# A change to a kernel

A Trainium2 kernel in raw Bass. Each change is traced through the code before it is run; then its result is given, and at the end why.

## The inputs

From the reference program:

~~~python
kernel_name = 'mk_vit_tower_postln_d1_tok_img768_r4_0d0924'
~~~

The reference program's inputs, by name, type and shape:

~~~text
x: float32 [64, 3, 96, 96]
L0_tok_w: float32 [192, 3, 16, 16]
L0_tok_b: float32 [192]
L0_attn_ln_w: float32 [192]
L0_attn_ln_b: float32 [192]
L0_attn_mf_in_w: float32 [768, 192]
L0_attn_mf_conv_w: float32 [384, 4]
L0_attn_mf_conv_b: float32 [384]
L0_attn_mf_xproj_w: float32 [44, 384]
L0_attn_mf_dt_w: float32 [384, 12]
L0_attn_mf_dt_b: float32 [384]
L0_attn_mf_A_log: float32 [384, 16]
L0_attn_mf_D: float32 [384]
L0_attn_mf_out_w: float32 [192, 384]
L0_attn_mb_in_w: float32 [768, 192]
L0_attn_mb_conv_w: float32 [384, 4]
L0_attn_mb_conv_b: float32 [384]
L0_attn_mb_xproj_w: float32 [44, 384]
L0_attn_mb_dt_w: float32 [384, 12]
L0_attn_mb_dt_b: float32 [384]
L0_attn_mb_A_log: float32 [384, 16]
L0_attn_mb_D: float32 [384]
L0_attn_mb_out_w: float32 [192, 384]
L0_attn_proj_w: float32 [192, 384]
L0_attn_proj_b: float32 [192]
L0_ffn_phi: float32 [192, 64, 1]
L0_ffn_scale: float32 [1]
L0_ffn_w1: float32 [64, 192, 768]
L0_ffn_b1: float32 [64, 768]
L0_ffn_w2: float32 [64, 768, 192]
L0_ffn_b2: float32 [64, 192]
~~~

## The kernel

This version passes the check below. Parts that the changes do not touch are left out, as marked.

~~~python
import concourse.bass as bass
from concourse import mybir
from contextlib import ExitStack
F32 = mybir.dt.float32
ALU = mybir.AluOpType
ACT = mybir.ActivationFunctionType
AX = mybir.AxisListType
IMAGES, COLORS, SIDE, PATCH = 64, 3, 96, 16
GRID = SIDE // PATCH
M = GRID * GRID
T = IMAGES * M
D = 192
DH = D // 2
# ... lines 14 to 17 left out
NSEG = 4
SEG = T // NSEG
SEG_IMAGES = IMAGES // NSEG
SEG_PAIRS = SEG_IMAGES // 2
PAIR = 2 * M
PAIRS = IMAGES // 2
BLOCKS = [(0, 128), (128, 128), (256, 128), (384, 128), (512, 64)]
KC = COLORS * PATCH * PATCH // 128
EXPERTS, HID = 64, 768
HC = HID // 128
QMAX = 127.0
ROUND = 12582912.0
BANK = 512
class Tally:
    def __init__(self, sem):
        self.sem, self.n, self.base, self.per = sem, 0, 0, 0
# ... lines 34 to 39 left out
    def add(self, instruction, count=1):
        instruction.then_inc(self.sem, count)
        self.n += count
        return self.n + self.base
    def settle(self, engine, instruction):
# ... lines 45 to 51 stand in the diff
def after(count):
    return count + 1
def allocate(nc, stack, buffers, shapes):
    for name, shape in shapes.items():
        buffers[name] = stack.enter_context(nc.sbuf_tensor(name, shape, F32))[:]
def semaphores(nc, mem, stack, names):
    return [mem.started[name] if name in STARTED else stack.enter_context(nc.semaphore(name)) for name in names.split()]
def bank(mem, k, cols=BANK, rows=128, off=0):
    return mem.psum[0:rows, k * BANK + off:k * BANK + off + cols]
PART = SEG // 2
def halves(mem, k, rows=128):
    return mem.psum[0:rows, k * BANK:(k + 2) * BANK].rearrange("p (a t) -> p a t", a=2)[:, :, 0:PART]
def in_halves(tile):
    return tile.rearrange("p (a t) -> p a t", a=2)
def weights_stage(nc, mem, w):
    with ExitStack() as stack:
        (loaded_tok, loaded, ident_steps, chain_sem, turned, copied, ready_tok, prod, acted) = semaphores(
            nc, mem, stack, "w_loaded_tok w_loaded w_ident w_chain w_turned w_copied w_ready_tok w_prod w_acted")
        loads = []
        def col(v, n, p):
            return v.rearrange("(n p) -> p n", p=p)
        loads.append((mem.w_bias, w["tok_b"].rearrange("(a n) -> a n", a=1).broadcast_to([PAIR, D])))
        loads.append((mem.proj_bias, w["proj_b"].rearrange("(a n) -> a n", a=1).broadcast_to([PAIR, D])))
        loads.append((mem.ln_w, col(w["ln_w"], 2, DH)))
        loads.append((mem.ln_b, col(w["ln_b"], 2, DH)))
        loads.append((mem.proj_raw, w["proj_w"].rearrange("(n p) m -> p n m", p=DH)))
# ... lines 78 to 84 stand in the diff
            loads.append((mem.dtw_raw[:, d], w[pre + "dt_w"].rearrange("(n p) m -> p n m", p=128)))
            loads.append((mem.out_raw[:, d], w[pre + "out_w"].rearrange("(n p) m -> p n m", p=DH)))
            loads.append((mem.conv_w[:, d], w[pre + "conv_w"].rearrange("(n p) m -> p n m", p=128)))
            loads.append((mem.a_log[:, d], w[pre + "A_log"].rearrange("(n p) m -> p n m", p=128)))
# ... lines 89 to 91 left out
        ident = mem.ident
        fills = []
# ... lines 94 to 99 left out
        for d in range(2):
# ... lines 101 to 105 left out
                          128, CH * XD, mem.xproj_wT[:, d].rearrange("p c m -> p (c m)"), XD))
            fills.append(("t", [(c * 128, mem.dtw_raw[:, d, c, :]) for c in range(CH)], DR, DI, mem.dt_wT[:, d], 128))
        for q in range(0, 4, 2):
            group = [((i * 2 + o) * DH, mem.proj_raw[:, o, (q + i) * DH:(q + i + 1) * DH]) for i in range(2) for o in range(2)]
# ... lines 110 to 117 stand in the diff
                fills.append(("p", (d, c), 128, D, mem.mix_wT[:, d, c, :], None))
        RING = 6
        with nc.Block() as block:
            @block.sync
            def _(sp):
                sp.dma_start(mem.tok_raw[:], w["tok_w"].rearrange("(n p) c h v -> p n (c h v)", p=DH)).then_inc(loaded_tok, 16)
                for dst, src in loads[0::2]:
                    sp.dma_start(dst, src, allow_slow_non_contiguous=True).then_inc(loaded, 16)
            @block.gpsimd
            def _(pool):
                step = Tally(ident_steps)
                step.settle(pool, nc.gpsimd.memset(ident[:], 0.0))
                step.add(nc.gpsimd.affine_select(out=ident[:], in_=ident[:], compare_op=ALU.not_equal, fill=1.0,
                                                 base=0, pattern=[[-1, 128]], channel_multiplier=1))
            @block.scalar
            def _(act):
                for dst, src in loads[1::2]:
                    act.dma_start(dst, src, allow_slow_non_contiguous=True).then_inc(loaded, 16)
                act.wait_ge(loaded, 16 * len(loads))
                nc.scalar.activation(mem.a_neg[:], mem.a_log[:], ACT.Exp).then_inc(acted, 1)
                act.wait_ge(prod, 1)
                nc.scalar.activation(mem.phi_n2[:], bank(mem, 6, EXPERTS, DH), ACT.Sqrt).then_inc(acted, 1)
            @block.vector
            def _(ve):
                chain = Tally(chain_sem)
                nc.vector.memset(mem.ones[:], 1.0).then_inc(copied, 1)
                ve.wait_ge(loaded_tok, 16)
# ... lines 145 to 148 left out
                for o in range(2):
                    nc.vector.tensor_scalar(mem.tokq[:, o], mem.tok_raw[:, o], mem.wq_inv[:, o:o + 1], ROUND,
                                            ALU.mult, ALU.add).then_inc(chain_sem, 1)
                    chain.n += 1
                ve.wait_ge(chain_sem, chain.n)
                for o in range(2):
                    nc.vector.tensor_scalar(mem.tok_raw[:, o], mem.tokq[:, o], ROUND, QMAX,
                                            ALU.subtract, ALU.min).then_inc(chain_sem, 1)
                    chain.n += 1
                ve.wait_ge(chain_sem, chain.n)
                for o in range(2):
                    nc.vector.tensor_scalar(mem.tokq[:, o], mem.tok_raw[:, o], -QMAX - 1.0, mem.wq_scale[:, o:o + 1],
                                            ALU.max, ALU.mult).then_inc(ready_tok, 1)
                for k, (kind, group, rows, width, dst, _) in enumerate(fills):
                    ve.wait_ge(turned, k + 1)
                    src = bank(mem, k % RING, width, rows)
                    if len(dst.shape) == 3:
                        src = src.rearrange("p (a b) -> p a b", a=dst.shape[1])
                    nc.vector.tensor_copy(dst, src).then_inc(copied, 1)
                ve.wait_ge(loaded, 16 * len(loads))
                chain.settle(ve, nc.vector.tensor_tensor(mem.phi_sq[:], mem.phi[:], mem.phi[:], ALU.mult))
                nc.vector.memset(mem.ones_col[:], 1.0).then_inc(ready_tok, 1)
                ve.wait_ge(acted, 2)
# ... lines 172 to 178 left out
            def _(pe):
                pe.wait_ge(ident_steps, 2)
                pe.wait_ge(ready_tok, 2)
                for k, (kind, group, rows, width, dst, srows) in enumerate(fills):
                    if k == n_tok_fills:
                        pe.wait_ge(loaded, 16 * len(loads))
                    if k >= RING:
                        pe.wait_ge(copied, k - RING + 2)
# ... lines 187 to 190 left out
                    else:
                        if group == (0, 0):
                            pe.wait_ge(copied, n_turns + 1)
# ... lines 194 to 197 left out
                    last.then_inc(turned, 1)
                pe.wait_ge(ready_tok, 3)
# ... lines 200 to 203 left out
def patch_loads(sp, mem, x, group, loaded):
    for color in range(COLORS):
        src = x[group * SEG_IMAGES:(group + 1) * SEG_IMAGES, color].rearrange("b (g k) v -> b g (k v)", k=PATCH)
        sp.dma_start(mem.rows[group % 2][:, color], src).then_inc(loaded[group % 2], 16)
def patch_stage(nc, mem, x, loaded):
    FILLS, RING = 12, 6
    PRODUCTS = SEG_PAIRS // 2
    with ExitStack() as stack:
        sorted_out, turned, act_free, dve_free, product, product_free = semaphores(
# ... lines 213 to 215 left out
        def pixels_out(q, f):
            kc, part = f // 2, f % 2
# ... lines 218 to 220 left out
        with nc.Block() as block:
            @block.sync
            def _(sp):
                for group in range(2, NSEG):
                    sp.wait_ge(sorted_out, COLORS * (group - 1))
                    patch_loads(sp, mem, x, group, loaded)
            @block.gpsimd
            def _(pool):
                with pool.Fori(0, NSEG // 2) as two:
                    for q in range(2):
                        pool.wait_ge(loaded[q], two * 48 + 48)
                        pool.wait_ge(turned, after(two * (2 * FILLS)))
                        stand_alone(pool, mem)
                        for color in range(COLORS):
                            src = mem.rows[q][:, color].rearrange("p (k v w) -> p k v w", v=GRID, w=PATCH)
                            dst = mem.patches[q][:, color].rearrange("p v (k w) -> p k v w", w=PATCH)
                            nc.gpsimd.tensor_copy(dst, src).then_inc(sorted_out, 1)
            @block.tensor
            def _(pe):
                with pe.Fori(0, NSEG // 2) as two:
                    for q in range(2):
                        group = two * 2 + q
                        pe.wait_ge(sorted_out, group * COLORS + COLORS)
                        for f in range(FILLS):
# ... lines 245 to 248 left out
                            kc, part = f // 2, f % 2
# ... lines 250 to 255 left out
                        for e in range(PRODUCTS):
                            pe.wait_ge(product_free, group * PRODUCTS + (e + 1))
                            for i in range(2):
                                pair = 2 * e + i
# ... lines 260 to 265 left out
            def _(act):
                act.sem_inc(act_free, 3)
                with act.Fori(0, NSEG // 2) as two:
                    for q in range(2):
                        group = two * 2 + q
                        for f in range(0, FILLS, 2):
                            act.wait_ge(turned, after(group * FILLS + (f + 1)))
                            nc.scalar.activation(pixels_out(q, f), fill_in(f), ACT.Copy).then_inc(act_free, 1)
# ... lines 274 to 293 left out
def quantise_stage(nc, mem):
    with ExitStack() as stack:
        chain_sem, top, spread, var_ready, std_ready, normed, turned, moved, kept = semaphores(
# ... lines 297 to 337 left out
            def _(pool):
                pool.wait_ge(chain_sem, 4)
                with pool.Fori(0, NSEG) as s:
                    pool.wait_ge(normed, s * S8 + S8)
                    stand_alone(pool, mem)
                    h = mem.h[:, bass.ds(s * S8, S8), :]
                    nc.gpsimd.tensor_tensor(h, h, mem.half_bias[:].unsqueeze(1).broadcast_to([PAIR, S8, D]),
                                            ALU.add).then_inc(kept, 1)
            @block.scalar
            def _(act):
                with act.Fori(0, NSEG) as s:
                    act.wait_ge(var_ready, s + 1)
                    nc.scalar.activation(mem.rstd[:], mem.rstd[:], ACT.Sqrt).then_inc(std_ready, 1)
                    for f in range(4):
                        half, part = f // 2, f % 2
                        act.wait_ge(turned, after(s * 4 + (f + 1)))
                        nc.scalar.activation(mem.hT[:, half, bass.ds(s * SEG + part * 288, 288)], bank(mem, 2 + f, 288, DH),
                                             ACT.Identity, bias=mem.ln_b[:, half:half + 1],
                                             scale=mem.ln_w[:, half:half + 1]).then_inc(moved, 1)
# ... lines 357 to 380 left out
            def _(pe):
                with pe.Fori(0, NSEG) as s:
                    for c in range(CH):
                        pe.wait_ge(free, after(s * CH + c))
                        for part in range(2):
                            for half in range(2):
                                last = nc.tensor.matmul(tile(c)[:, part],
                                                        mem.in_wT[:, d, half, c * 128:(c + 1) * 128],
                                                        mem.hT[:, half, bass.ds(s * SEG + part * PART, PART)],
                                                        start=half == 0, stop=half == 1)
                        last.then_inc(projected, 1)
            @block.scalar
            def _(act):
                with act.Fori(0, NSEG) as s:
                    for c in range(CH):
                        act.wait_ge(projected, s * CH + (c + 1))
                        stand_alone(act, mem)
                        nc.scalar.activation(in_halves(mem.u[:, c, bass.ds(s * SEG, SEG)]), tile(c), ACT.Identity,
                                             bias=mem.conv_b[:, d, c:c + 1], scale=mem.conv_w[:, d, c, 3:4]).then_inc(started, 1)
                    for c in range(CH):
                        u = mem.u[:, c, bass.ds(s * SEG, SEG)]
                        act.wait_ge(tapped, s * (6 * CH) + 6 * (c + 1))
                        stand_alone(act, mem)
                        nc.scalar.activation(u, u, ACT.Silu).then_inc(activated, 1)
# ... lines 405 to 460 left out
            def _(sp):
                with sp.Fori(0, NSEG) as s:
                    sp.wait_ge(xd_kept, s + 1)
                    sp.dma_start(mem.c_dram[d, :, bass.ds(s * SEG, SEG)], mem.xd[DR + NS:XD, :]).then_inc(c_out, 16)
                sp.wait_ge(c_out, after(16 * NSEG))
# ... lines 466 to 554 left out
            def _(sp):
                def state(s, n, p):
                    sp.wait_ge(z_made, after(s * OUTS + (n * CH + 3 if not is_static(n, 0) else 0)))
                    src = mem.c_dram[d, bass.ds(n, 1), bass.ds(s * SEG, SEG)]
                    sp.dma_start(mem.c_all[p][:], src.broadcast_to([128, SEG])).then_inc(c_loaded[p], 16)
                with sp.Fori(0, NSEG) as s:
                    each_state(sp, s, state)
# ... lines 562 to 669 left out
OUT_BLOCK = [0, 1, 2, 4, 3, 0, 1, 2, 3, 4, 0, 1, 2, 3, 4]
def gate_stage(nc, mem, d):
    with ExitStack() as stack:
# ... lines 673 to 677 left out
        with nc.Block() as block:
            @block.tensor
            def _(pe):
                with pe.Fori(0, NSEG) as s:
# ... lines 682 to 698 left out
                    for e in range(OUTS):
                        pe.wait_ge(out_kept, s * OUTS + (e + 1))
                        for i in range(2):
                            pair = 2 * e + i
# ... lines 703 to 708 left out
            def _(act):
                with act.Fori(0, NSEG) as s:
                    for c in range(CH):
                        act.wait_ge(z_made, s * CH + (c + 1))
                        act.wait_ge(gated, after(s * CH))
                        nc.scalar.activation(in_halves(mem.silu_z[c][:]), z_psum[c % 2], ACT.Silu).then_inc(z_gated, 1)
# ... lines 715 to 733 left out
def layernorm_steps(nc, mem, ve, chain, s, var_ready, std_ready):
    stand_alone(ve, mem)
    for i in range(SEG_PAIRS):
        row = mem.h[:, bass.ds(s * SEG_PAIRS + i, 1), :].rearrange("p a m -> p (a m)")
# ... lines 738 to 741 left out
        last = nc.vector.bn_aggr(mem.moments[:, i, :], mem.stats[:, i, :])
# ... lines 743 to 746 left out
def route_stage(nc, mem):
    P8 = SEG_PAIRS
    STEPS = P8 + 2 + P8 + 4 + 10
    with ExitStack() as stack:
# ... lines 751 to 758 left out
        with nc.Block() as block:
            @block.vector
            def _(ve):
# ... lines 762 to 765 left out
                with ve.Fori(0, NSEG) as s:
# ... lines 767 to 769 left out
                    for i in range(P8):
                        row = mem.h[:, bass.ds(s * P8 + i, 1), :].rearrange("p a m -> p (a m)")
# ... lines 772 to 780 left out
                    for i in range(P8):
                        row = mem.h[:, bass.ds(s * P8 + i, 1), :].rearrange("p a m -> p (a m)")
# ... lines 783 to 806 left out
                    for i in range(2):
                        nc.vector.tensor_scalar(mem.d_pair[:, :, i, :], bank(mem, 3, P8 * EXPERTS, PAIR).rearrange("p (a n) -> p a n", a=P8),
                                                mem.mask[:, i:i + 1], None, ALU.mult).then_inc(d_masked, 1)
# ... lines 810 to 813 left out
                    for f in range(4):
                        half, part = f // 2, f % 2
                        ve.wait_ge(mixed, after(s * 4 + (f + 1)))
                        dst = mem.xs[:, half].rearrange("p n b -> p b n")[:, bass.ds(s * SEG_IMAGES + part * 8, 8), :]
                        nc.vector.tensor_copy(dst, bank(mem, 4 + f % 2, BANK, DH).rearrange("p (b n) -> p b n", n=EXPERTS)).then_inc(mixed_kept, 1)
# ... lines 819 to 822 left out
            def _(act):
                with act.Fori(0, NSEG) as s:
                    act.wait_ge(var_ready, s + 1)
                    nc.scalar.activation(mem.rstd[:], mem.rstd[:], ACT.Sqrt).then_inc(std_ready, 1)
                    act.wait_ge(sq_ready, s + 1)
                    nc.scalar.activation(mem.norm[:], mem.norm[:], ACT.Sqrt).then_inc(root_ready, 1)
                    for f in range(4):
                        half, part = f // 2, f % 2
                        act.wait_ge(xn_turned, s * 4 + (f + 1))
                        nc.scalar.activation(mem.xnT[:, half, part * 288:(part + 1) * 288], bank(mem, 4 + f, 288, DH),
                                             ACT.Copy).then_inc(xn_kept, 1)
                    act.wait_ge(logits_made, s + 1)
                    nc.scalar.activation(mem.lT[:], logits_psum, ACT.Copy).then_inc(logits_kept, 1)
# ... lines 836 to 839 left out
                    for f in range(2):
                        act.wait_ge(c_turned, after(s * 2 + (f + 1)))
                        stand_alone(act, mem)
                        nc.scalar.activation(mem.cT[:, bass.ds(s * P8 + 4 * f, 4), :],
                                             bank(mem, 6 + f, 4 * PAIR).rearrange("p (a t) -> p a t", a=4), ACT.Copy).then_inc(c_kept, 1)
            @block.tensor
            def _(pe):
                with pe.Fori(0, NSEG) as s:
                    pe.wait_ge(xn_ready, s + 1)
                    for f in range(4):
                        half, part = f // 2, f % 2
# ... lines 851 to 878 left out
                    for f in range(4):
                        half, part = f // 2, f % 2
                        if f >= 2:
                            pe.wait_ge(mixed_kept, after(s * 4 + (f - 1)))
                        for i in range(4):
                            pair = part * 4 + i
# ... lines 885 to 888 left out
                    for f in range(2):
                        for i in range(4):
                            last = nc.tensor.transpose(bank(mem, 6 + f, PAIR, 128, i * PAIR),
                                                       mem.c_pair[:, 4 * f + i].rearrange("p i n -> p (i n)"),
# ... lines 893 to 1044 stand in the diff
                        nc.vector.tensor_scalar(row, row, mem.moments[:, i, 0:1], mem.rstd[:, i:i + 1],
                                                ALU.subtract, ALU.mult).then_inc(final, 1)
                chain.end(NSEG)
            @block.sync
            def _(sp):
                with sp.Fori(0, NSEG) as s:
                    sp.wait_ge(final, s * P8 + P8)
                    sp.dma_start(out[bass.ds(s * P8, P8)].rearrange("a p m -> p a m"), mem.h[:, bass.ds(s * P8, P8), :]).then_inc(sent, 16)
                sp.wait_ge(sent, 16 * NSEG)
def build(nc, w, out):
    buffers = {}
# ... lines 1056 to 1065 stand in the diff
        buffers["started"] = {name: stack.enter_context(nc.semaphore(name)) for name in STARTED}
        mixer = stack.enter_context(ExitStack())
        allocate(nc, mixer, buffers, {
            "in_wT": [DH, 2, 2, 2 * DI], "mix_wT": [128, 2, CH, D], "xproj_wT": [128, 2, CH, XD], "dt_wT": [DR, 2, DI],
            "conv_w": [128, 2, CH, 4], "conv_b": [128, 2, CH], "dt_b": [128, 2, CH], "d_skip": [128, 2, CH],
            "a_neg": [128, 2, CH, NS], "ln_w": [DH, 2], "ln_b": [DH, 2],
        })
        with ExitStack() as early:
# ... lines 1074 to 1080 stand in the diff
                "patches0": [96, COLORS, GRID, PATCH * PATCH], "patches1": [96, COLORS, GRID, PATCH * PATCH],
                "pixT0": [128, KC, SEG], "pixT1": [128, KC, SEG],
            })
            for x in ("rows", "patches", "pixT"):
                buffers[x] = [buffers[f"{x}{i}"] for i in range(2)]
# ... lines 1086 to 1094 left out
        with ExitStack() as during:
# ... lines 1096 to 1098 left out
            for x, n in (("decay", CH), ("state", CH), ("z", CH), ("c_all", 2), ("in_blk", 2)):
                buffers[x] = [buffers[f"{x}{c}"] for c in range(n)]
        with ExitStack() as gating:
            allocate(nc, gating, buffers, {**{f"{x}{c}": [128, SEG] for x in ("silu_z", "gated") for c in range(CH)},
                                      "y_stage": [128, 15 * 128]})
# ... lines 1104 to 1110 stand in the diff
        with ExitStack() as routing:
            allocate(nc, routing, buffers, {
                "sq": [PAIR, SEG_PAIRS, D], "norm": [PAIR, SEG_PAIRS], "xn": [PAIR, SEG_PAIRS, D], "xnT": [DH, 2, SEG],
# ... lines 1114 to 1131 stand in the diff
            def _(sp):
                for group in range(2):
                    patch_loads(sp, mem, w["x"], group, rows_loaded)
                for sem in mem.started.values():
                    sp.sem_inc(sem, 1)
        weights_stage(nc, mem, w)
        patch_stage(nc, mem, w["x"], rows_loaded)
        quantise_stage(nc, mem)
        for d in range(2):
            conv_stage(nc, mem, d)
            dt_stage(nc, mem, d)
            scan_stage(nc, mem, d)
            gate_stage(nc, mem, d)
        with nc.Block() as block:
            @block.sync
# ... lines 1147 to 1155 stand in the diff
         "w1": "L0_ffn_w1", "b1": "L0_ffn_b1", "w2": "L0_ffn_w2", "b2": "L0_ffn_b2",
         **{f"{way}_{name}": f"L0_attn_{way}_{name}" for way in ("mf", "mb") for name in MIXER}}
def kernel(**inputs):
    import numpy as np
    import concourse.bacc as bacc
    from concourse.bass_utils import run_bass_kernel_spmd as run
    nc = bacc.Bacc("TRN2", target_bir_lowering=False, num_devices=1)
    arrays, w = {}, {}
    for short, name in NAMES.items():
# ... lines 1165 to 1170 stand in the diff
    got = run(nc, [arrays], core_ids=[0]).results[0]["out"]
    return got.reshape(IMAGES, M, D)
~~~

## The check

Each version is built for the chip and then run in the instruction-level simulator with its race detector on. The run must end, and the outputs must be finite and agree with the reference within bounds. A version can fail by a data race, a semaphore race, a deadlock, NaN or inf, wrong values, a read of memory that it has not written, or a refusal by the build. The simulator fills memory that was never written with NaN and refuses most reads of bytes that still belong to an earlier tile. The race detector takes semaphore waits and drains, with what follows from them, as order. Queue order serves between TensorE's matmuls and transposes, except in the row-tile case below; on another engine it does not order a compute instruction's write after an earlier compute instruction's read, whatever the distance. It also counts as data races, when nothing orders them, two engines on one PSUM bank and 32-partition quadrant, reads included; two matmuls from different row tiles of one tiling mode into one bank and quadrant; and two Pool instructions in which different Q7 cores both read or both write the same 16 partitions, the cores being counted from each operand's start partition. A wait on an engine's compute instruction covers its earlier compute instructions. Most reads of SBUF or PSUM bytes last written under another tensor's name are refused, padding included.

## Change 1, to the kernel above

~~~diff
--- before.py
+++ after.py
@@ -45,7 +45,7 @@
         engine.wait_ge(self.sem, self.add(instruction))
 def stand_alone(engine, mem):
     engine.sem_inc(mem.passed, 1)
-STARTED = ("x_turned q_turned q_moved o_turned o_slots_ready e_hidden_ready r_mixed r_d_turned r_c_turned r_mixed_kept "
+STARTED = ("x_turned q_turned q_moved o_staged r_mixed r_d_turned r_c_turned r_mixed_kept "
            "r_c_kept r_slot_shift r_d_masked").split() + [f"{name[0]}{d}{name[1:]}" for d in range(2) for name in (
                "c_free d_b_kept d_exp d_rest_kept d_dtu_kept d_c_out d_b_turned d_chain d_dtu_turned s_z_made g_z_gated "
                "g_gated g_y_turned g_out_made").split()]
@@ -78,7 +78,6 @@
         loads.append((mem.phi, w["phi"].rearrange("(n p) m o -> p n (m o)", p=DH)))
         loads.append((mem.phi_scale, w["scale"].rearrange("(a n) -> a n", a=1).broadcast_to([DH, 1])))
         loads.append((mem.b1_raw, w["b1"]))
-        loads.append((mem.b2_raw, w["b2"]))
         for d, pre in enumerate(("mf_", "mb_")):
             loads.append((mem.in_raw[:, d], w[pre + "in_w"].rearrange("(n p) m -> p n m", p=128)))
             loads.append((mem.xproj_raw[:, d], w[pre + "xproj_w"]))
@@ -110,8 +109,6 @@
             fills.append(("t", group, DH, 4 * DH, mem.proj_wT[:, q:q + 2, :].rearrange("p a m -> p (a m)"), DH))
         fills.append(("t", [(c * EXPERTS, mem.b1_raw[:, c * 128:(c + 1) * 128]) for c in range(HC)], 128, HC * EXPERTS,
                       mem.b1T[:].rearrange("p n c -> p c n"), EXPERTS))
-        fills.append(("t", [(c * EXPERTS, mem.b2_raw[:, c * DH:(c + 1) * DH]) for c in range(2)], DH, 2 * EXPERTS,
-                      mem.b2T[:].rearrange("p c n -> p (c n)"), EXPERTS))
         n_turns = len(fills)
         for d in range(2):
             for c in range(CH):
@@ -893,152 +890,191 @@
                                                        mem.ident[0:PAIR, 0:PAIR])
                         last.then_inc(c_turned, 1)
 SLOTS = 8
-WARM_UP = 5
+HALF_HID = HID // 2
 def expert_loads(engine, mem, w1, w2, n, slot, loaded):
     engine.dma_start(mem.w1[slot][:], w1[bass.ds(n, 1)].rearrange("n (a p) h -> p (n a) h", p=DH)).then_inc(loaded[slot], 16)
     engine.dma_start(mem.w2[slot][:], w2[bass.ds(n, 1)].rearrange("n (a p) h -> p (n a) h", p=128)).then_inc(loaded[slot], 16)
-def expert_stage(nc, mem, w1, w2, loaded):
+def expert_stage(nc, mem, w1, w2, loaded, sent, returned):
     with ExitStack() as stack:
-        (up_made, biased, hidden_ready, down_made, down_kept) = semaphores(
-            nc, mem, stack, "e_up_made e_biased e_hidden_ready e_down_made e_down_kept")
+        (up_made, act_copied, ve_copied, turned, biased, hidden_ready, down_made, down_kept, staged) = semaphores(
+            nc, mem, stack, "e_up_made e_act_copied e_ve_copied e_turned e_biased e_hidden_ready e_down_made e_down_kept e_staged")
+        def up_psum(k, half):
+            return bank(mem, 2 * (k % 2) + half, HALF_HID, IMAGES)
+        def turned_psum(k):
+            return bank(mem, 4 + k % 2, HC * IMAGES)
+        def down_psum(k):
+            return bank(mem, 6 + k % 2, D, IMAGES)
         with nc.Block() as block:
             @block.sync
             def _(sp):
+                def send(n, k):
+                    sp.wait_ge(down_kept, n + 3)
+                    sp.dma_start(mem.ys_dram[:, bass.ds(n, 1), :].rearrange("b n m -> b (n m)"), mem.ys_out[k % 2][:]).then_inc(sent[k % 2], 16)
                 with sp.Fori(0, EXPERTS // SLOTS - 1) as turn:
                     for slot in range(SLOTS):
-                        sp.wait_ge(down_made, turn * SLOTS + (slot + 1))
+                        sp.wait_ge(down_made, turn * SLOTS + (slot + 3))
                         expert_loads(sp, mem, w1, w2, turn * SLOTS + (slot + SLOTS), slot, loaded)
+                        send(turn * SLOTS + slot, slot)
+                for slot in range(SLOTS):
+                    send(EXPERTS - SLOTS + slot, slot)
+                for k in range(2):
+                    sp.wait_ge(sent[k], 16 + 16 * (EXPERTS // 2))
+                for s in range(NSEG):
+                    for i in range(2):
+                        src = mem.ys_dram[s * SEG_IMAGES + i:(s + 1) * SEG_IMAGES:2].rearrange("a n m -> n a m")
+                        sp.dma_start(mem.slots[i * EXPERTS:(i + 1) * EXPERTS, s * SEG_PAIRS:(s + 1) * SEG_PAIRS], src).then_inc(returned[s], 16)
             @block.tensor
             def _(pe):
-                def up(turn, slot):
-                    n = turn * SLOTS + slot
-                    pe.wait_ge(loaded[slot], turn * 32 + 32)
-                    pe.wait_ge(biased, n + 1)
-                    for c in range(HC):
+                for sem in (up_made, turned, down_made):
+                    pe.sem_inc(sem, 2)
+                def up(n, slot, loads_before):
+                    pe.wait_ge(loaded[slot], loads_before + 32)
+                    pe.wait_ge(act_copied, n + 1)
+                    pe.wait_ge(ve_copied, n + 1)
+                    pe.wait_ge(staged, n + 3)
+                    for part in range(2):
                         for half in range(2):
-                            last = nc.tensor.matmul(bank(mem, slot % 2, IMAGES, 128, c * IMAGES),
-                                                    mem.w1[slot][:, half, c * 128:(c + 1) * 128],
-                                                    mem.xs[:, half, bass.ds(n, 1), :].rearrange("p n b -> p (n b)"),
+                            last = nc.tensor.matmul(up_psum(slot, part), mem.xs_now[slot % 2][:, half, :],
+                                                    mem.w1[slot][:, half, part * HALF_HID:(part + 1) * HALF_HID],
                                                     start=half == 0, stop=half == 1)
                     last.then_inc(up_made, 1)
-                def down(turn, slot):
-                    n = turn * SLOTS + slot
-                    pe.wait_ge(hidden_ready, after(n + 1))
+                def turn_up(n, slot):
+                    pe.wait_ge(act_copied, n + 3)
+                    pe.wait_ge(ve_copied, n + 3)
+                    pe.wait_ge(biased, n + 1)
+                    stand_alone(pe, mem)
+                    for c in range(HC):
+                        last = nc.tensor.transpose(turned_psum(slot)[:, c * IMAGES:(c + 1) * IMAGES],
+                                                   mem.up_out[slot % 2][:, c * 128:(c + 1) * 128], mem.ident[0:IMAGES, 0:IMAGES])
+                    last.then_inc(turned, 1)
+                def down(n, slot):
+                    pe.wait_ge(hidden_ready, n + 3)
                     pe.wait_ge(down_kept, n + 1)
-                    for half in range(2):
-                        for c in range(HC):
-                            last = nc.tensor.matmul(bank(mem, 2 + slot % 2, IMAGES, DH, half * IMAGES),
-                                                    mem.w2[slot][:, c, half * DH:(half + 1) * DH],
-                                                    mem.hidden[slot % 2][:, c * IMAGES:(c + 1) * IMAGES],
-                                                    start=c == 0, stop=c == HC - 1)
+                    for c in range(HC):
+                        last = nc.tensor.matmul(down_psum(slot), mem.hidden[slot % 2][:, c * IMAGES:(c + 1) * IMAGES],
+                                                mem.w2[slot][:, c, :], start=c == 0, stop=c == HC - 1)
                     last.then_inc(down_made, 1)
-                for _ in range(WARM_UP):
-                    nc.tensor.matmul(bank(mem, 4, BANK), mem.ident[:], mem.cT[:].rearrange("p a t -> p (a t)")[:, 0:BANK],
-                                     start=True, stop=True)
-                with pe.Fori(0, EXPERTS // SLOTS) as turn:
-                    up(turn, 0)
-                    for slot in range(1, SLOTS):
-                        up(turn, slot)
-                        down(turn, slot - 1)
-                    down(turn, SLOTS - 1)
+                up(0, 0, 0)
+                up(1, 1, 0)
+                turn_up(0, 0)
+                with pe.Fori(0, EXPERTS // SLOTS - 1) as turn:
+                    for slot in range(SLOTS):
+                        n = turn * SLOTS + slot
+                        up(n + 2, (slot + 2) % SLOTS, turn * 32 + (slot + 2) // SLOTS * 32)
+                        turn_up(n + 1, (slot + 1) % SLOTS)
+                        down(n, slot)
+                for slot in range(SLOTS):
+                    n = EXPERTS - SLOTS + slot
+                    if n + 2 < EXPERTS:
+                        up(n + 2, slot + 2, (EXPERTS // SLOTS - 1) * 32)
+                    if n + 1 < EXPERTS:
+                        turn_up(n + 1, slot + 1)
+                    down(n, slot)
+            @block.gpsimd
+            def _(pool):
+                pool.sem_inc(staged, 2)
+                with pool.Fori(0, EXPERTS // SLOTS) as turn:
+                    for slot in range(SLOTS):
+                        n = turn * SLOTS + slot
+                        pool.wait_ge(up_made, n + 1)
+                        stand_alone(pool, mem)
+                        nc.gpsimd.tensor_copy(mem.xs_now[slot % 2][:], mem.xs[:, :, bass.ds(n, 1), :].rearrange("p a n b -> p a (n b)")).then_inc(staged, 1)
             @block.scalar
             def _(act):
-                with act.Fori(0, EXPERTS // SLOTS) as turn:
-                    for slot in range(SLOTS):
-                        n = turn * SLOTS + slot
-                        act.wait_ge(biased, n + 3)
-                        act.wait_ge(down_kept, n + 1)
-                        nc.scalar.activation(mem.hidden[slot % 2][:], mem.biased[slot % 2][:], ACT.Gelu).then_inc(hidden_ready, 1)
+                act.sem_inc(act_copied, 2)
+                act.sem_inc(hidden_ready, 2)
+                def copy(n, k):
+                    act.wait_ge(up_made, n + 3)
+                    act.wait_ge(turned, n + 1)
+                    nc.scalar.activation(mem.up_out[k % 2][:, HALF_HID:HID], up_psum(k, 1), ACT.Copy).then_inc(act_copied, 1)
+                def gelu(n, k):
+                    act.wait_ge(biased, n + 3)
+                    act.wait_ge(down_made, n + 1)
+                    nc.scalar.activation(mem.hidden[k % 2][:], mem.biased[k % 2][:], ACT.Gelu).then_inc(hidden_ready, 1)
+                copy(0, 0)
+                with act.Fori(0, EXPERTS // 2 - 1) as two:
+                    for k in range(2):
+                        copy(two * 2 + (k + 1), k + 1)
+                        gelu(two * 2 + k, k)
+                copy(EXPERTS - 1, 1)
+                gelu(EXPERTS - 2, 0)
+                gelu(EXPERTS - 1, 1)
             @block.vector
             def _(ve):
-                ve.sem_inc(biased, 2)
-                ve.sem_inc(down_kept, 2)
-                def bias(turn, slot):
-                    n = turn * SLOTS + slot
-                    ve.wait_ge(up_made, n + 1)
-                    if slot < 2:
-                        ve.wait_ge(hidden_ready, after(turn * SLOTS))
-                    else:
-                        ve.wait_ge(hidden_ready, after(n - 1))
+                for sem in (ve_copied, biased, down_kept):
+                    ve.sem_inc(sem, 2)
+                def copy(n, k):
+                    ve.wait_ge(up_made, n + 3)
+                    ve.wait_ge(turned, n + 1)
+                    nc.vector.tensor_copy(mem.up_out[k % 2][:, 0:HALF_HID], up_psum(k, 0)).then_inc(ve_copied, 1)
+                def bias(n, k):
+                    ve.wait_ge(turned, n + 3)
+                    ve.wait_ge(hidden_ready, n + 1)
                     b1 = mem.b1T[:, bass.ds(n, 1), :].rearrange("p n c -> p (n c)").unsqueeze(2).broadcast_to([128, HC, IMAGES])
-                    nc.vector.tensor_tensor(mem.biased[slot % 2][:].rearrange("p (c b) -> p c b", c=HC),
-                                            bank(mem, slot % 2, HC * IMAGES).rearrange("p (c b) -> p c b", c=HC), b1,
-                                            ALU.add).then_inc(biased, 1)
-                def keep(turn, slot):
-                    n = turn * SLOTS + slot
-                    ve.wait_ge(down_made, n + 1)
-                    b2 = mem.b2T[:, :, bass.ds(n, 1)].broadcast_to([DH, 2, IMAGES])
-                    nc.vector.tensor_tensor(mem.ys[:, :, :, bass.ds(n, 1)].rearrange("p a b n -> p a (b n)"),
-                                            bank(mem, 2 + slot % 2, 2 * IMAGES, DH).rearrange("p (a b) -> p a b", a=2), b2,
-                                            ALU.add).then_inc(down_kept, 1)
-                with ve.Fori(0, EXPERTS // SLOTS) as turn:
-                    bias(turn, 0)
-                    for slot in range(1, SLOTS):
-                        bias(turn, slot)
-                        keep(turn, slot - 1)
-                    keep(turn, SLOTS - 1)
-def combine_stage(nc, mem, out):
+                    nc.vector.tensor_tensor(mem.biased[k % 2][:].rearrange("p (c b) -> p c b", c=HC),
+                                            turned_psum(k).rearrange("p (c b) -> p c b", c=HC), b1, ALU.add).then_inc(biased, 1)
+                def keep(n, k, sends_before):
+                    ve.wait_ge(down_made, n + 3)
+                    ve.wait_ge(sent[k % 2], sends_before + 16)
+                    nc.vector.tensor_copy(mem.ys_out[k % 2][:], down_psum(k)).then_inc(down_kept, 1)
+                copy(0, 0)
+                copy(1, 1)
+                bias(0, 0)
+                with ve.Fori(0, EXPERTS // 2 - 1) as two:
+                    for k in range(2):
+                        copy(two * 2 + (k + 2), k)
+                        bias(two * 2 + (k + 1), k + 1)
+                        keep(two * 2 + k, k, two * 16)
+                bias(EXPERTS - 1, 1)
+                for k in range(2):
+                    keep(EXPERTS - 2 + k, k, (EXPERTS // 2 - 1) * 16)
+def combine_stage(nc, mem, out, b2_loaded, returned):
     P8 = SEG_PAIRS
     with ExitStack() as stack:
-        (staged, turned, slots_ready, summed, joined, chain_sem, var_ready, std_ready, final, sent, c_staged) = semaphores(
-            nc, mem, stack, " ".join("o_" + x for x in
-                                "staged turned slots_ready summed joined chain var std final sent c_staged".split()))
+        (staged, biased, summed, joined, chain_sem, var_ready, std_ready, final, sent) = semaphores(
+            nc, mem, stack, "o_staged o_biased o_summed o_joined o_chain o_var o_std o_final o_sent")
         with nc.Block() as block:
             @block.scalar
             def _(act):
                 with act.Fori(0, NSEG) as s:
-                    act.wait_ge(turned, after(s * P8))
-                    stand_alone(act, mem)
-                    nc.scalar.activation(mem.ys_seg[:], mem.ys[:, :, bass.ds(s * SEG_IMAGES, SEG_IMAGES), :].rearrange("p a b n -> p a (b n)"),
-                                         ACT.Copy).then_inc(staged, 1)
-                    for i in range(P8):
-                        act.wait_ge(turned, after(s * P8 + (i + 1)))
-                        act.wait_ge(summed, s * P8 + (i + 1))
-                        nc.scalar.activation(mem.ys_pair[i % 2][:], bank(mem, i % 2, D), ACT.Copy).then_inc(slots_ready, 1)
                     act.wait_ge(var_ready, s + 1)
                     nc.scalar.activation(mem.rstd[:], mem.rstd[:], ACT.Sqrt).then_inc(std_ready, 1)
             @block.gpsimd
             def _(pool):
-                with pool.Fori(0, NSEG) as s:
-                    pool.wait_ge(summed, s * P8 + 2)
-                    stand_alone(pool, mem)
-                    nc.gpsimd.tensor_copy(mem.c_seg[:], mem.cT[:, bass.ds(s * P8, P8), :]).then_inc(c_staged, 1)
+                with pool.Fori(0, NSEG // 2) as two:
+                    for q in range(2):
+                        pool.wait_ge(summed, two * (2 * P8) + (q * P8 + 1))
+                        stand_alone(pool, mem)
+                        nc.gpsimd.tensor_copy(mem.c_seg[q], mem.cT[:, bass.ds(two * (2 * P8) + q * P8, P8), :]).then_inc(staged, 1)
             @block.tensor
             def _(pe):
-                pe.sem_inc(summed, 2)
-                with pe.Fori(0, NSEG) as s:
-                    pe.wait_ge(staged, s + 1)
-                    pe.wait_ge(c_staged, s + 1)
-                    def turn(i):
-                        if i >= 2:
-                            pe.wait_ge(slots_ready, after(s * P8 + (i - 1)))
-                        else:
-                            pe.wait_ge(slots_ready, after(s * P8))
-                        for half in range(2):
-                            last = nc.tensor.transpose(bank(mem, i % 2, DH, 128, half * DH), mem.ys_seg[:, half, i * 128:(i + 1) * 128],
-                                                       mem.ident[0:DH, 0:DH])
-                        last.then_inc(turned, 1)
-                    def total(i):
-                        pe.wait_ge(slots_ready, after(s * P8 + (i + 1)))
-                        pe.wait_ge(joined, s * P8 + (i + 1))
-                        nc.tensor.matmul(bank(mem, 2 + i % 2, D, PAIR), mem.c_seg[:, i, :], mem.ys_pair[i % 2][:],
-                                         start=True, stop=True).then_inc(summed, 1)
-                    turn(0)
-                    for i in range(1, P8):
-                        turn(i)
-                        total(i - 1)
-                    total(P8 - 1)
+                pe.sem_inc(summed, 2 * P8)
+                with pe.Fori(0, NSEG // 2) as two:
+                    for q in range(2):
+                        pe.wait_ge(staged, two * 2 + (q + 1))
+                        pe.wait_ge(biased, two * 2 + (q + 1))
+                        for i in range(P8):
+                            pair = two * (2 * P8) + (q * P8 + i)
+                            pe.wait_ge(joined, pair + 1)
+                            nc.tensor.matmul(bank(mem, i % 4, D, PAIR), mem.c_seg[q][:, i, :],
+                                             mem.slots[:, bass.ds(pair, 1), :].rearrange("p a m -> p (a m)"),
+                                             start=True, stop=True).then_inc(summed, 1)
             @block.vector
             def _(ve):
                 chain = Tally(chain_sem)
-                ve.sem_inc(joined, 2)
+                ve.sem_inc(joined, 4)
+                ve.wait_ge(b2_loaded, 32)
+                for s in range(NSEG):
+                    ve.wait_ge(returned[s], 32)
+                    rows = mem.slots[:, s * P8:(s + 1) * P8, :]
+                    nc.vector.tensor_tensor(rows, rows, mem.b2_rows[:].unsqueeze(1).broadcast_to([128, P8, D]), ALU.add).then_inc(biased, 1)
                 with ve.Fori(0, NSEG) as s:
                     chain.begin(s, P8 + 2)
                     for i in range(P8):
                         row = mem.h[:, bass.ds(s * P8 + i, 1), :].rearrange("p a m -> p (a m)")
-                        ve.wait_ge(summed, s * P8 + (i + 3))
-                        nc.vector.tensor_tensor(row, row, bank(mem, 2 + i % 2, D, PAIR), ALU.add).then_inc(joined, 1)
-                    ve.wait_ge(joined, s * P8 + (P8 + 2))
+                        ve.wait_ge(summed, s * P8 + (i + 1 + 2 * P8))
+                        nc.vector.tensor_tensor(row, row, bank(mem, i % 4, D, PAIR), ALU.add).then_inc(joined, 1)
+                    ve.wait_ge(joined, s * P8 + (P8 + 4))
                     layernorm_steps(nc, mem, ve, chain, s, var_ready, std_ready)
                     for i in range(P8):
                         row = mem.h[:, bass.ds(s * P8 + i, 1), :].rearrange("p a m -> p (a m)")
@@ -1056,10 +1092,11 @@
     with ExitStack() as stack:
         buffers["psum"] = stack.enter_context(nc.psum_tensor("psum", [128, 8 * BANK], F32))[:]
         buffers["c_dram"] = w["c_scratch"]
+        buffers["ys_dram"] = w["ys_scratch"]
         buffers["passed"] = stack.enter_context(nc.semaphore("passed"))
         allocate(nc, stack, buffers, {
             "ident": [128, 128], "ones": [1, 128], "h": [PAIR, PAIRS, D], "proj_bias": [PAIR, D], "half_bias": [PAIR, D],
-            "b1T": [128, EXPERTS, HC], "b2T": [DH, 2, EXPERTS], "phi": [DH, 2, EXPERTS],
+            "b1T": [128, EXPERTS, HC], "phi": [DH, 2, EXPERTS],
             "stats": [PAIR, SEG_PAIRS, 6], "moments": [PAIR, SEG_PAIRS, 2], "rstd": [PAIR, SEG_PAIRS],
             "h_max": [PAIR, NSEG], "one_max": [PAIR, 1], "top_max": [1, 1], "q_scale": [PAIR, 1], "q_inv": [PAIR, 1],
         })
@@ -1074,7 +1111,7 @@
             allocate(nc, early, buffers, {
                 "tok_raw": [DH, 2, 768], "tokq": [DH, 2, 768], "tok_wT": [128, KC, D], "w_bias": [PAIR, D],
                 "in_raw": [128, 2, 6, D], "xproj_raw": [XD, 2, DI], "dtw_raw": [128, 2, CH, DR], "out_raw": [DH, 2, 2, DI],
-                "proj_raw": [DH, 2, 2 * D], "proj_wT": [DH, 4, D], "b1_raw": [EXPERTS, HID], "b2_raw": [EXPERTS, D],
+                "proj_raw": [DH, 2, 2 * D], "proj_wT": [DH, 4, D], "b1_raw": [EXPERTS, HID],
                 "a_log": [128, 2, CH, NS], "phi_sq": [DH, 2, EXPERTS], "phi_n2": [DH, EXPERTS], "phi_scale": [DH, 1],
                 "ones_col": [DH, DH], "wq_max": [DH, 2], "wq_scale": [DH, 2], "wq_inv": [DH, 2],
                 "rows0": [96, COLORS, PATCH * SIDE], "rows1": [96, COLORS, PATCH * SIDE],
@@ -1104,7 +1141,7 @@
             for x in ("silu_z", "gated"):
                 buffers[x] = [buffers[f"{x}{c}"] for c in range(CH)]
         mixer.close()
-        allocate(nc, stack, buffers, {"xs": [DH, 2, EXPERTS, IMAGES], "cT": [128, PAIRS, PAIR], "mask": [PAIR, 2]})
+        allocate(nc, stack, buffers, {"xs": [DH, 2, EXPERTS, IMAGES], "cT": [128, PAIRS, PAIR], "mask": [PAIR, 2], "b2_rows": [128, D]})
         allocate(nc, stack, buffers, {**{f"w1_{i}": [DH, 2, HID] for i in range(SLOTS)}, **{f"w2_{i}": [128, HC, D] for i in range(SLOTS)}})
         buffers["w1"] = [buffers[f"w1_{i}"] for i in range(SLOTS)]
         buffers["w2"] = [buffers[f"w2_{i}"] for i in range(SLOTS)]
@@ -1114,18 +1151,18 @@
                 "lT": [EXPERTS, SEG], "eT": [EXPERTS, SEG], "tok_stat": [EXPERTS, SEG_IMAGES], "slot_stat": [PAIR, SEG_PAIRS],
                 "c_soft": [PAIR, SEG_PAIRS, EXPERTS], "d_pair": [PAIR, SEG_PAIRS, 2, EXPERTS], "c_pair": [PAIR, SEG_PAIRS, 2, EXPERTS],
             })
-        allocate(nc, stack, buffers, {"ys": [DH, 2, IMAGES, EXPERTS]})
-        with ExitStack() as working:
-            allocate(nc, working, buffers, {f"{x}{i}": [128, HC * IMAGES] for x in ("biased_", "hidden_") for i in range(2)})
-            buffers["biased"] = [buffers["biased_0"], buffers["biased_1"]]
-            buffers["hidden"] = [buffers["hidden_0"], buffers["hidden_1"]]
-        with ExitStack() as ending:
-            allocate(nc, ending, buffers, {"ys_pair0": [128, D], "ys_pair1": [128, D]})
-            buffers["ys_pair"] = [buffers["ys_pair0"], buffers["ys_pair1"]]
-        buffers["ys_seg"] = buffers["xs"][:].rearrange("p a n b -> p (a n b)")[:, 0:2 * SEG_IMAGES * EXPERTS].rearrange("p (a m) -> p a m", a=2)
-        buffers["c_seg"] = buffers["w2"][0][:].rearrange("p a m -> p (a m)")[:, 0:SEG_PAIRS * PAIR].rearrange("p (a t) -> p a t", a=SEG_PAIRS)
+        allocate(nc, stack, buffers, {"slots": [128, PAIRS, D]})
+        allocate(nc, stack, buffers, {
+            **{f"xs_now{i}": [DH, 2, IMAGES] for i in range(2)}, **{f"up_out{i}": [IMAGES, HID] for i in range(2)},
+            **{f"biased{i}": [128, HC * IMAGES] for i in range(2)}, **{f"hidden{i}": [128, HC * IMAGES] for i in range(2)},
+            **{f"ys_out{i}": [IMAGES, D] for i in range(2)}, **{f"c_seg{i}": [128, SEG_PAIRS, PAIR] for i in range(2)}})
+        for x in ("xs_now", "up_out", "biased", "hidden", "ys_out", "c_seg"):
+            buffers[x] = [buffers[f"{x}{i}"] for i in range(2)]
         mem = type("Memory", (), buffers)
         rows_loaded = semaphores(nc, mem, stack, "rows_loaded0 rows_loaded1")
+        b2_loaded, = semaphores(nc, mem, stack, "b2_loaded")
+        slots_returned = semaphores(nc, mem, stack, " ".join(f"slots_returned{i}" for i in range(NSEG)))
+        slots_sent = semaphores(nc, mem, stack, "slots_sent0 slots_sent1")
         slots_loaded = semaphores(nc, mem, stack, " ".join(f"slot_loaded{i}" for i in range(SLOTS)))
         with nc.Block() as block:
             @block.sync
@@ -1147,9 +1184,13 @@
             def _(sp):
                 for slot in range(SLOTS):
                     expert_loads(sp, mem, w["w1"], w["w2"], slot, slot, slots_loaded)
+                for sem in slots_sent:
+                    sp.sem_inc(sem, 16)
+                for i in range(2):
+                    sp.dma_start(mem.b2_rows[i * EXPERTS:(i + 1) * EXPERTS], w["b2"]).then_inc(b2_loaded, 16)
         route_stage(nc, mem)
-        expert_stage(nc, mem, w["w1"], w["w2"], slots_loaded)
-        combine_stage(nc, mem, out)
+        expert_stage(nc, mem, w["w1"], w["w2"], slots_loaded, slots_sent, slots_returned)
+        combine_stage(nc, mem, out, b2_loaded, slots_returned)
 MIXER = ("in_w", "conv_w", "conv_b", "xproj_w", "dt_w", "dt_b", "A_log", "D", "out_w")
 NAMES = {"x": "x", "tok_w": "L0_tok_w", "tok_b": "L0_tok_b", "ln_w": "L0_attn_ln_w", "ln_b": "L0_attn_ln_b",
          "proj_w": "L0_attn_proj_w", "proj_b": "L0_attn_proj_b", "phi": "L0_ffn_phi", "scale": "L0_ffn_scale",
@@ -1165,6 +1206,7 @@
         a = np.ascontiguousarray(inputs[name])
         arrays["in_" + short] = a
         w[short] = nc.dram_tensor("in_" + short, a.shape, F32, kind="ExternalInput").ap()
+    w["ys_scratch"] = nc.dram_tensor("ys_scratch", (IMAGES, EXPERTS, D), F32, kind="Internal").ap()
     w["c_scratch"] = nc.dram_tensor("c_scratch", (2, NS, T), F32, kind="Internal").ap()
     out = nc.dram_tensor("out", (PAIRS, PAIR, D), F32, kind="ExternalOutput").ap()
     build(nc, w, out)
~~~

### Trace

1. The hunks, in order.
- STARTED drops `o_turned o_slots_ready e_hidden_ready` and gains `o_staged`.
- The load, the fill and the buffers of `b2_raw`/`b2T` go; `b2_rows` [128, D] arrives.
- `expert_stage` is rewritten: up in banks 0-3, transposes in 4-5, down in 6-7, results through `ys_out` and `ys_dram` into `slots`, and new semaphores `sent`, `returned`, `staged` and others.
- `combine_stage` is rewritten: Pool copies `cT` into `c_seg[q]`, VectorE adds `b2_rows` to `slots`, TensorE sums into banks 0-3.
- `build` allocates `slots`, `xs_now`, `up_out`, `biased`, `hidden`, `ys_out`, `c_seg`, adds semaphores, loads `b2_rows`, and passes the new arguments; `kernel` adds `ys_scratch`.

2. Removed b2 path. One load and one fill disappear together. Waits use `len(loads)` and `n_turns = len(fills)`, so the counts follow by themselves. `b2T` has no remaining reader in the printed lines.

3. Space at the expert stage. Large tiles in bytes per partition: w1 49152, w2 36864, xs 32768, h 24576, cT 9216, slots 24576. The small new tiles are 1024 + 6144 + 6144 + 1536 + 4608 = 19456. With about 6 KiB of constants the sum is near 202 KB, against about 208 KiB (212992 bytes) usable by the Trainium skill's page on SBUF. It fits with roughly 10 KB over.

4. Expert up and staging. Does TensorE read `xs_now` before Pool writes it? `e_staged` is not in STARTED and begins at 2 by `pool.sem_inc(staged, 2)`. up(0) waits for 3, hence for one real copy. up(n) waits for n+3, which is n+1 copies. Pool copy n waits for `up_made` n+1, base 2, so n-1 real ups: up(n-2) has left the buffer. At n=63 the wait is 64, or 62 ups. Consistent.

5. Expert PSUM and `up_out`. up(n) waits `act_copied` and `ve_copied` n+1, both base 2, so copy n-2 has emptied the bank pair. The two copies read banks 2k and 2k+1 separately, so ScalarE and VectorE do not meet in one bank. Copy n waits `turned` n+1, so transpose n-2 is done with `up_out`. turn_up(n) waits for n+1 real copies of each half and for bias n-2. Bias n waits for gelu n-2, gelu n for down n-2, and down n for gelu n and keep n-2. Every buffer of two is closed by a base-2 count.

6. Does this order deadlock? TensorE runs up 0, up 1, turn 0, then up(n+2), turn(n+1), down(n). VectorE runs copy 0, copy 1, bias 0, then copy(n+2), bias(n+1), keep(n). ScalarE runs copy 0, then copy(n+1), gelu(n). up(2) needs copy 0 from both; turn(1) needs both copies of 1; gelu(0) needs bias 0, which needs turn 0; down(0) needs gelu(0). Nothing waits forward. The last trip of VectorE's loop, two=30, copies 62 and 63; the tail has bias 63 and keeps 62 and 63. ScalarE's tail does copy 63, gelu 62, gelu 63. The counts end at 64 above their base of 2.

7. Weights and sends. The slot reload waits `down_made` n+3, which is down(n) complete. up(n+2) at slot 6 waits `turn*32 + 32 + 32`, the reload of slot 0. keep n waits `sent[k]` for 16 + 16 × earlier sends of that parity, so only one send per semaphore is in flight, as the DMA page of the Trainium skill advises. The final wait 16 + 512 covers 32 sends before `ys_dram` is read. `returned[s]` reaches 32 only when both DMAs land. This hand-over closes.

8. Combine, VectorE side. `b2_loaded` at 32 covers two DMAs, and `returned[s]` at 32 precedes each add, which then raises `biased`. TensorE's `biased >= two*2 + (q+1)` is s+1 from base 0, so `slots` of segment s are biased before its matmuls. Banks: `joined` starts at 4 and matmul `pair` waits for pair+1, so bank i%4 has been read. VectorE waits `summed` at s*8 + i + 17 with base 16, one matmul exactly. Good.

9. Combine, is `c_seg` written before TensorE reads it? The new list fetches "o_staged", and `semaphores` returns `mem.started[name]` for names in STARTED. The first block runs `sp.sem_inc(sem, 1)` over them. So `staged` enters at 1, not 0. TensorE waits `pe.wait_ge(staged, two * 2 + (q + 1))`, without `after`.
- s=0: wait 1, met before any Pool copy.
- s=1: wait 2, met by Pool's first copy, into `c_seg[0]`, while the matmuls read `c_seg[1]`.
- s=2: wait 3, met by copy 1, yet copy 2 is needed.
- s=3: wait 4, met by copy 2.
Each wait is one copy short.

10. Could another wait order the pair? `biased` comes from VectorE, whose instructions wait on `b2_loaded` and `returned`, neither of which Pool raises. `joined` comes from VectorE after `summed`. Pool raises only `staged` (and `passed`, which no printed line waits on). So Pool's write of `mem.c_seg[q]` and the first matmul reading `mem.c_seg[q][:, i, :]` are unordered. The engines run independently by the Trainium skill's architecture page.

11. The reuse of `c_seg` also needs a look. Pool waits `summed >= two*16 + q*8 + 1` and `pe.sem_inc(summed, 2 * P8)` gives base 16. At s=2 the wait is 17: one real matmul. Matmuls 1 to 7 of segment 0 still read `c_seg[0]`. A safe point would be 24. At s=3 the wait is 25, nine matmuls, while 9 to 15 may read `c_seg[1]`. This is a second unordered pair, a write after reads.

12. Which symptom comes first? At s=0 Pool's copy of 576 columns has no wait to hold it (summed is set to 16 at once), while TensorE must still wait for a VectorE add over 1536 columns behind a DMA return. In simulated time the copy probably lands first, so an unwritten read of `c_seg` is less likely than the detector reporting the unordered pair. No increments compete ambiguously for a wait: `staged` simply counts Pool's copies from 1.

13. Weighing. The expert stage appears sound. The combine stage has a read of `c_seg` that no wait orders after Pool's copy, on every schedule, and a rewrite of it that waits for one matmul instead of eight. The forecast is a data race on `c_seg` between Pool and TensorE; an unwritten read is the distant alternative.

Verdict before the run: it fails with a data race (chance of passing: 4 in 100).

### Result

The version failed with a data race.

~~~text
RaceCondition: Single-core race (core 0)
READ(c_seg0) without proper synchronization with prior op WRITE(c_seg0) which is Pool instruction #554, but this READ is only synchronized with Pool instructions through #553.
Prior Instruction I-6913 :  PL TensorCopy out=[dt.float32@c_seg0_set:[[576, 128], [1, 576]]] in=[dt.float32@cT_set:R[Pool_tmp_6918][[2304, 128], [1, 576]]]  update:S[o_staged]++1
Current Instruction I-6960 :  PE Matmult out=[dt.float32@psum_set:[[4096, 72], [1, 192]]] in=[dt.float32@slots_set:R[PE_tmp_6958][[6144, 128], [1, 192]], dt.float32@c_seg0_set:[[576, 128], [1, 72]]] start_tensor_calc=True stop_tensor_calc=True tile_size=(128, 128) tile_position=(0, 0)  update:S[o_summed]++1
~~~

## Trying a fix

Step 9 found this: Pool #554, I-6913, writes `c_seg0` and raises `o_staged`; I-6960, the TensorE reader, is ordered only through Pool #553. Its wait lacks `after`. Step 11's early rewrite at s=2 and s=3 is mended too: Pool must wait for `P8` matmuls, not 1.

~~~diff
--- before.py
+++ after.py
@@ -1044,5 +1044,5 @@
                 with pool.Fori(0, NSEG // 2) as two:
                     for q in range(2):
-                        pool.wait_ge(summed, two * (2 * P8) + (q * P8 + 1))
+                        pool.wait_ge(summed, two * (2 * P8) + (q * P8 + P8))
                         stand_alone(pool, mem)
                         nc.gpsimd.tensor_copy(mem.c_seg[q], mem.cT[:, bass.ds(two * (2 * P8) + q * P8, P8), :]).then_inc(staged, 1)
@@ -1052,5 +1052,5 @@
                 with pe.Fori(0, NSEG // 2) as two:
                     for q in range(2):
-                        pe.wait_ge(staged, two * 2 + (q + 1))
+                        pe.wait_ge(staged, after(two * 2 + (q + 1)))
                         pe.wait_ge(biased, two * 2 + (q + 1))
                         for i in range(P8):
~~~

The four `staged` waits become 2 to 5, so each segment follows its own copy. Pool's waits become 8, 16, 24 and 32; base 16 meets the first two, while the others need 8 and 16 real matmuls, which end the buffer's earlier use. No circular wait appears and no space is added. What remains is a fault that the stopped run hid, in later combine trips or in the output values. Chance of passing: 90 in 100.

The patched version stopped with an error in the simulator.

~~~text
RuntimeError: Attempt to update semaphore #165 o_final but uncleared and last updated by w_acted
~~~

### A second try, on top of the first

The run now reaches output semaphore `o_final`, so the `c_seg` race is gone and a second fault shows. Semaphore #165 is the one that `w_acted` held. `w_acted` closes `weights_stage`'s list, so its exit stack frees it first. Likely freed numbers return oldest first once fresh ones run out: `o_final` is then the first reused and `o_sent` the second, two short. Change 1 set this off: counted from its printed lists, it adds 7 for hand-overs and 4 in the expert stage, and drops 2 from `STARTED` and 1 in the combine stage, net 8. A repair that saves semaphores has to save at least two. One `returned` can carry the `b2_rows` loads and all eight returns, awaited only at 160. The four bias adds can be the four starting counts of `joined`. That saves five.

~~~diff
--- before.py
+++ after.py
@@ -923,5 +923,5 @@
                     for i in range(2):
                         src = mem.ys_dram[s * SEG_IMAGES + i:(s + 1) * SEG_IMAGES:2].rearrange("a n m -> n a m")
-                        sp.dma_start(mem.slots[i * EXPERTS:(i + 1) * EXPERTS, s * SEG_PAIRS:(s + 1) * SEG_PAIRS], src).then_inc(returned[s], 16)
+                        sp.dma_start(mem.slots[i * EXPERTS:(i + 1) * EXPERTS, s * SEG_PAIRS:(s + 1) * SEG_PAIRS], src).then_inc(returned, 16)
             @block.tensor
             def _(pe):
@@ -1029,9 +1029,9 @@
                 for k in range(2):
                     keep(EXPERTS - 2 + k, k, (EXPERTS // 2 - 1) * 16)
-def combine_stage(nc, mem, out, b2_loaded, returned):
+def combine_stage(nc, mem, out, returned):
     P8 = SEG_PAIRS
     with ExitStack() as stack:
-        (staged, biased, summed, joined, chain_sem, var_ready, std_ready, final, sent) = semaphores(
-            nc, mem, stack, "o_staged o_biased o_summed o_joined o_chain o_var o_std o_final o_sent")
+        (staged, summed, joined, chain_sem, var_ready, std_ready, final, sent) = semaphores(
+            nc, mem, stack, "o_staged o_summed o_joined o_chain o_var o_std o_final o_sent")
         with nc.Block() as block:
             @block.scalar
@@ -1053,5 +1053,4 @@
                     for q in range(2):
                         pe.wait_ge(staged, after(two * 2 + (q + 1)))
-                        pe.wait_ge(biased, two * 2 + (q + 1))
                         for i in range(P8):
                             pair = two * (2 * P8) + (q * P8 + i)
@@ -1063,10 +1062,8 @@
             def _(ve):
                 chain = Tally(chain_sem)
-                ve.sem_inc(joined, 4)
-                ve.wait_ge(b2_loaded, 32)
+                ve.wait_ge(returned, 32 + 32 * NSEG)
                 for s in range(NSEG):
-                    ve.wait_ge(returned[s], 32)
                     rows = mem.slots[:, s * P8:(s + 1) * P8, :]
-                    nc.vector.tensor_tensor(rows, rows, mem.b2_rows[:].unsqueeze(1).broadcast_to([128, P8, D]), ALU.add).then_inc(biased, 1)
+                    nc.vector.tensor_tensor(rows, rows, mem.b2_rows[:].unsqueeze(1).broadcast_to([128, P8, D]), ALU.add).then_inc(joined, 1)
                 with ve.Fori(0, NSEG) as s:
                     chain.begin(s, P8 + 2)
@@ -1161,6 +1158,5 @@
         mem = type("Memory", (), buffers)
         rows_loaded = semaphores(nc, mem, stack, "rows_loaded0 rows_loaded1")
-        b2_loaded, = semaphores(nc, mem, stack, "b2_loaded")
-        slots_returned = semaphores(nc, mem, stack, " ".join(f"slots_returned{i}" for i in range(NSEG)))
+        slots_returned, = semaphores(nc, mem, stack, "slots_returned")
         slots_sent = semaphores(nc, mem, stack, "slots_sent0 slots_sent1")
         slots_loaded = semaphores(nc, mem, stack, " ".join(f"slot_loaded{i}" for i in range(SLOTS)))
@@ -1188,8 +1184,8 @@
                     sp.sem_inc(sem, 16)
                 for i in range(2):
-                    sp.dma_start(mem.b2_rows[i * EXPERTS:(i + 1) * EXPERTS], w["b2"]).then_inc(b2_loaded, 16)
+                    sp.dma_start(mem.b2_rows[i * EXPERTS:(i + 1) * EXPERTS], w["b2"]).then_inc(slots_returned, 16)
         route_stage(nc, mem)
         expert_stage(nc, mem, w["w1"], w["w2"], slots_loaded, slots_sent, slots_returned)
-        combine_stage(nc, mem, out, b2_loaded, slots_returned)
+        combine_stage(nc, mem, out, slots_returned)
 MIXER = ("in_w", "conv_w", "conv_b", "xproj_w", "dt_w", "dt_b", "A_log", "D", "out_w")
 NAMES = {"x": "x", "tok_w": "L0_tok_w", "tok_b": "L0_tok_b", "ln_w": "L0_attn_ln_w", "ln_b": "L0_attn_ln_b",
~~~

Five fewer semaphores leave fresh numbers for `o_final` and `o_sent` if two were missing. The count 160 is 32 for `b2_rows` plus 128 for eight returns, so nothing is read early. Matmul 0 waits for `joined` 1, the first bias add; matmul 4 waits for 5, all four adds and the first join, so bank reuse is kept. The risk is that number reuse follows a rule that the left-out lines or blocks decide. Chance of passing: 84 in 100.

The patched version passed the check.

The last try passes, which confirms that saving five semaphores suffices, not how many were short. "4 in the expert stage" and "net 8" are false: the stage goes from 4 fresh names to 9, so 5 and 9. The patch cures both faults, but segment 0's bias add no longer starts before later returns land. No hunk ran alone, and nothing ran on a chip.

## Why change 1 failed

The deciding rule, from the Trainium skill's architecture page, is that engines run in parallel and synchronize only through semaphores. A chip would be exposed too: a matmul could read `c_seg` before its copy. Before the change, `c_staged` was not in `STARTED` and rose from 0, so `s + 1` meant `s + 1` copies. Pool's wait, `s * P8 + 2` with base 2, counted all matmuls of the earlier segments.

The second fault has its own rule. The same page gives a NeuronCore 256 semaphores (some are reserved), and the simulator refuses an update of one that still holds another name's uncleared count. The kernel before the change passed with nine fewer of them taken, counted as the printed lists take them.

The trace in hindsight. The forecast was right about the first fault. Steps 9 and 10 decided it, and the message settled step 12's doubt in favour of the reported unordered pair over an unwritten read. Step 11's unordered rewrite of `c_seg`, 17 and 25 where 24 and 32 are needed, is mended in the patched version, whose wait adds `P8`; no message reports it. The trace checks SBUF space in step 3 but never counts semaphores, and so misses the fault that the first run hid.

One false step: step 5 says "Every buffer of two is closed by a base-2 count". `ys_out` is also a pair, and its writer waits on `sent[k % 2]`, whose base is 16, as step 7 itself counts.

To carry over. When a change rewrites a stage and edits the list of pre-raised semaphores, check each listed name's waits for the offset of one, check that a copy into a reused buffer waits for the last reader of the earlier round, and count the semaphores that it adds as well as the bytes.
